# A change to a kernel

A Trainium2 kernel in raw Bass. Each change is traced through the code before it is run; then its result is given, and at the end why.

## The inputs

From the reference program:

~~~python
kernel_name = 'mk_adj_preln_d4_adj_r2_1e66c8'
~~~

The reference program's inputs, by name, type and shape:

~~~text
x: float32 [128, 64, 256]
adj: bool [128, 64, 64]
L0_gnn_Wq: float32 [256, 256]
L0_gnn_bq: float32 [256]
L0_gnn_Wk: float32 [256, 256]
L0_gnn_bk: float32 [256]
L0_gnn_Wv: float32 [256, 256]
L0_gnn_bv: float32 [256]
L0_gnn_Wo: float32 [256, 256]
L0_gnn_bo: float32 [256]
L1_gnn_Wq: float32 [256, 256]
L1_gnn_Wk: float32 [256, 256]
L1_gnn_Wv: float32 [256, 256]
L1_gnn_Wo: float32 [256, 256]
L1_gnn_bo: float32 [256]
L2_gnn_W: float32 [4, 256, 256]
L2_gnn_bW: float32 [4, 256]
L2_gnn_attn: float32 [4, 256, 256]
L2_gnn_A_w: float32 [256, 1024]
L2_gnn_fc_w: float32 [256, 256]
L2_gnn_g1_w: float32 [256, 256]
L2_gnn_g2_w: float32 [256, 256]
L2_gnn_gbias: float32 [256]
L3_gnn_map_w: float32 [256, 256]
L3_gnn_map_b: float32 [256]
L3_gnn_q_w: float32 [256, 256]
L3_gnn_q_b: float32 [256]
L3_gnn_k_w: float32 [256, 256]
L3_gnn_k_b: float32 [256]
L3_gnn_gcn_map_w: float32 [256, 256]
L3_gnn_gcn_map_b: float32 [256]
L3_gnn_gcn_W: float32 [32, 32]
~~~

## The kernel

This version passes the check below. Parts that the changes do not touch are left out, as marked.

~~~python
from contextlib import ExitStack
import math
import numpy as np
import concourse.bass as bass
from concourse import mybir
ALU = mybir.AluOpType
ACT = mybir.ActivationFunctionType
AX = mybir.AxisListType
F32 = mybir.dt.float32
F32R = mybir.dt.float32r
BF16 = mybir.dt.bfloat16
U8 = mybir.dt.uint8
P = 128
S = 64
D = 256
KC = D // P
PAIRS = 2
TOK = PAIRS * P
# ... lines 19 to 24 left out
BASE = 160
ROWS = BASE % LINE
HELD_BY_ROWS = (BASE + 64) % LINE
# ... lines 28 to 34 stand in the diff
        return ctx.enter_context(nc.sbuf_tensor(name, shape, dtype))
    pad = at // mybir.dt.size(dtype)
    flat = ctx.enter_context(nc.sbuf_tensor(name, [shape[0], pad + n], dtype, align_bytes=LINE))[:, pad:pad + n]
# ... lines 38 to 43 left out
        self.sem, self.per_group, self.base = sem, per_group, 0
# ... lines 45 to 47 left out
class Group:
    def __init__(self, reg, c):
        self.reg, self.c, self.slot = reg, c, c % 2
    def back(self, k):
        return Group(self.reg, self.c - k)
    def times(self, n):
        return self.c * n if self.reg is None else self.reg * (2 * n) + self.c * n
    def exists(self, groups):
        return self.reg is not None or 0 <= self.c < groups
def after(eng, signal, g, k=None, apart=None):
    k = signal.per_group if k is None else k
    c = g.c
    if g.reg is None and c >= signal.count:
        c, k = signal.count - 1, signal.per_group
    const = signal.base + signal.per_group * c + k
    if g.reg is not None:
        eng.wait_ge(signal.sem, g.reg * (2 * signal.per_group) + const)
        if apart is not None:
            eng.sem_inc(apart.waits_passed.sem, 1)
    elif c >= 0:
        eng.wait_ge(signal.sem, const)
def known(eng, signal, g, k=None, apart=None):
    if g.reg is None:
        after(eng, signal, g, k, apart)
def after_dma(eng, signals, g, apart=None):
    signal = signals[g.slot]
    const = signal.base + 8 * (g.c - g.slot) + 16
    if g.reg is None:
        if const > 0:
            eng.wait_ge(signal.sem, const)
    else:
        eng.wait_ge(signal.sem, g.reg * 16 + const)
        if apart is not None:
            eng.sem_inc(apart.waits_passed.sem, 1)
def run_steps(eng, step, groups, lag, ahead=0):
    head = (lag + 3) // 2 * 2
    body = (groups - head - ahead) // 2 * 2
    for s in range(head):
        step(Group(None, s))
    with eng.Fori(head // 2, (head + body) // 2) as i:
        step(Group(i, 0))
        step(Group(i, 1))
    for s in range(head + body, groups + lag):
        step(Group(None, s))
class Core:
    def __init__(self, nc, ctx, groups):
        self.nc, self.ctx, self.groups = nc, ctx, groups
# ... lines 95 to 97 left out
        self.ps = ctx.enter_context(nc.psum_tensor("banks", [P, 8, BANK], F32))
        self.x_res = tile(ctx, nc, "x_res", [P, 2, PAIRS, D], F32)
        self.y = tile(ctx, nc, "y", [P, 2, PAIRS, D], F32)
    def named_signal(self, name, per_group=1):
        if name not in self.signals:
            self.signals[name] = Signal(self.ctx.enter_context(self.nc.semaphore(name)), per_group)
# ... lines 104 to 110 left out
    def keep_busy(self, bank, n):
        for _ in range(n):
            self.nc.tensor.matmul(self.ps[:, bank, 0:P], self.ident, self.ident, start=True, stop=True)
# ... lines 114 to 126 left out
        self.sem = sem
# ... lines 128 to 134 left out
class LayerNorm:
    def __init__(self, core, ctx):
        nc = core.nc
        sb = lambda n, shape, dt=F32, at=HELD: tile(ctx, nc, f"ln_{n}", shape, dt, at)
        self.core, self.nc = core, nc
        self.ahead = 0
# ... lines 141 to 151 left out
        self.x_loaded, self.y_stored = d("x_loaded"), d("y_stored")
# ... lines 153 to 159 left out
        self.hT_hi_ready = s("hT_hi_ready")
        self.hT_lo_ready = s("hT_lo_ready")
        self.own_signals = [self.stats_ready, self.mean_var_ready, self.var_eps_ready, self.rstd_ready,
# ... lines 163 to 171 stand in the diff
    def group(self, g):
        if g.reg is None and not self.done <= g.c < GROUPS + self.ahead:
            return None
        return g
    def ready_f32(self, g):
        return self.next_f32 if g.reg is None and g.c >= GROUPS else self.want_f32
    def load(self, sp, g):
        after(sp, self.h_ready, g.back(2), apart=self.core)
        src, row = self.x_dram, g
        if g.reg is None and g.c >= GROUPS:
            src, row = self.next_dram, Group(None, g.c - GROUPS)
            after_dma(sp, self.y_stored, row)
        sp.dma_start(self.x[:, g.slot], tokens_of(src, row)).then_inc(self.x_loaded[g.slot].sem, 16)
    def statistics(self, dve, g, first):
# ... lines 186 to 189 left out
        after_dma(dve, self.x_loaded, g)
# ... lines 191 to 193 left out
    def variance(self, dve, g):
        nc, u = self.nc, g.slot
        after(dve, self.stats_ready, g, apart=self.core)
# ... lines 197 to 202 left out
        nc.vector.scalar_tensor_tensor(out=self.var_eps[:, u], in0=var, scalar=LN_EPS, in1=var, op0=ALU.add,
# ... lines 204 to 216 left out
    def apply(self, act, g):
        u = g.slot
        if g.reg is None:
            after_dma(act, self.x_loaded, g)
# ... lines 221 to 240 left out
    def evacuate_lo(self, dve, g, bank):
        u = g.slot
        after(dve, self.hT_hi_ready, g)
        self.nc.vector.tensor_tensor(self.hT_lo[:, u], self.core.ps[:, bank, :].rearrange("p (c t) -> p c t", c=KC),
                                     self.hT_hi[:, u], ALU.subtract).then_inc(self.hT_lo_ready.sem, 1)
# ... lines 246 to 252 left out
class EarlyLoads:
# ... lines 254 to 256 left out
    def issue(self, sp, g):
        if g.reg is None and self.FIRST <= g.c <= self.LAST:
            for dst, src in self.loads[g.c - self.FIRST::self.LAST - self.FIRST + 1]:
                sp.dma_start(dst, src).then_inc(self.loaded.sem, 16)
# ... lines 261 to 264 left out
def attention_layer(core, ln, tag, x_dram, y_dram, adj, matrices, biases, heads, static_mask, weights, loaded_early,
                    early, products=None, next_weights=None, following=None):
    nc, ps, groups = core.nc, core.ps, core.groups
    HD = D // heads
    HPC = P // HD
    NT = HPC // 2
    ROWS_OF_TILE = PAIRS * KC * 2
    BLOCKS = PAIRS * 2
    small_heads = NT == 2
# ... lines 274 to 276 left out
    with ctx:
        sb = lambda n, shape, dt=F32, at=HELD: tile(ctx, nc, f"{tag}_{n}", shape, dt, at)
        w_stage, w_hi, w_lo = weights.raw, weights.hi, weights.lo
        b_col = sb("b_col", [P, 3, KC])
# ... lines 281 to 294 left out
        if small_heads:
            oT = sb("oT", [P, 2, KC, TOK])
        oT_hi = sb("oT_hi", [P, 2, KC, TOK], F32R, ROWS)
        oT_lo = sb("oT_lo", [P, 2, KC, TOK], F32R, ROWS)
        x_res, y = core.x_res, core.y
# ... lines 300 to 302 left out
        x_res_loaded, adj_loaded, y_stored = d("x_res_loaded"), d("adj_loaded"), d("y_stored")
        allowed_ready = s("allowed_ready")
        mask_ready = s("mask_ready")
        q_in_psum, k_in_psum, v_in_psum = s("q_in_psum"), s("k_in_psum"), s("v_in_psum")
# ... lines 307 to 312 left out
        shifted_ready = s("shifted_ready" + sfx, NT)
# ... lines 314 to 318 left out
        oT_in_psum, oT_hi_ready, oT_lo_ready = s("oT_in_psum"), s("oT_hi_ready"), s("oT_lo_ready")
        proj_in_psum, x_bo_ready, y_ready = s("proj_in_psum"), s("x_bo_ready"), s("y_ready")
        used = ln.used + ["x_res_loaded", "adj_loaded", "y_stored", "mask_ready", "q_in_psum",
                          "k_in_psum", "v_in_psum", "q_ready", "k_bd_act_ready",
                          "v_act_ready", "v_dve_ready", "oT_in_psum", "oT_hi_ready", "oT_lo_ready", "proj_in_psum", "y_ready"]
# ... lines 324 to 327 left out
        used += [n + sfx for n in ("scores_in_psum", "smax_ready", "shifted_ready", "prob_ready",
                                   "probT_in_psum", "probT_ready", "rz_ready", "z_ready", "weighted_ready")]
        B_HT = 0
        B_OT = 6
        B_Q, B_K, B_V, B_PROJ = 1, 0 if small_heads else 2, 1, 3
        B_S = 2 if small_heads else 4
        B_PT = [4, 5] if small_heads else [2]
# ... lines 335 to 341 left out
        def heads_of_v(b, c):
            return ps[b * S:(b + 1) * S, B_V, :].rearrange("q (p n) -> q p n", p=PAIRS)[
# ... lines 344 to 346 left out
        g0 = Group(None, 0)
        if first:
            ln.done = 1
            matrix_loaded = [core.once(f"setup_matrix_{n}_" + tag) for n in range(4)]
# ... lines 351 to 356 stand in the diff
            if first:
                ln.load(sp, g0)
# ... lines 359 to 362 left out
            if bq is not None:
                for n, b in enumerate((bq, bk, bv)):
                    sp.dma_start(b_col[:, n], b).then_inc(w_loaded.sem, 16)
            sp.dma_start(bo_row[:], everywhere(bo)).then_inc(w_loaded.sem, 16)
            def step(g):
                gn = ln.group(g.back(-1))
                if g.reg is None and g.c == EarlyLoads.FIRST - 1:
                    after_dma(sp, y_stored, Group(None, -2))
                    after_dma(sp, y_stored, Group(None, -1))
                if gn is not None:
                    ln.load(sp, gn)
                if g.reg is None and g.c == EarlyLoads.FIRST:
# ... lines 375 to 381 left out
                if r.exists(groups):
                    after(sp, x_bo_ready, r.back(2), apart=core)
                    sp.dma_start(x_res[:, r.slot], tokens_of(x_dram, r)).then_inc(x_res_loaded[r.slot].sem, 16)
                e = g.back(3)
                if e.exists(groups):
                    after(sp, y_ready, e, apart=core)
                    sp.dma_start(tokens_of(y_dram, e), y[:, e.slot]).then_inc(y_stored[e.slot].sem, 16)
            run_steps(sp, step, groups, 3, ahead=2)
# ... lines 390 to 393 left out
        def _(pool):
            if first:
                pool.wait_ge(core.minus_half_ready.sem, 1)
                ln.root(pool, g0)
            pool.wait_ge(w_loaded.sem, 16 * n_loads)
# ... lines 399 to 405 stand in the diff
                                            ALU.subtract).then_inc(oT_lo_ready.sem, 1)
                if gn is not None:
# ... lines 408 to 415 left out
                if g.exists(groups):
                    after_dma(pool, adj_loaded, g, apart=core)
                    known(pool, scores_in_psum, g.back(2), apart=core)
                    if static_mask is None:
                        nc.gpsimd.tensor_scalar(mask[:, g.slot], adj_u8[:, g.slot], -1.0, MASKED,
                                                ALU.add, ALU.mult).then_inc(mask_ready.sem, 1)
                    else:
                        nc.gpsimd.tensor_scalar(allowed[:, g.slot], adj_u8[:, g.slot], -1.0, MASKED,
                                                ALU.add, ALU.mult).then_inc(allowed_ready.sem, 1)
# ... lines 425 to 429 left out
                if r.exists(groups):
                    after_dma(pool, x_res_loaded, r)
                    known(pool, y_ready, r.back(2))
                    nc.gpsimd.tensor_tensor(x_bo[:, r.slot], x_res[:, r.slot],
                                            bo_row[:].unsqueeze(1).to_broadcast([P, PAIRS, D]),
                                            ALU.add).then_inc(x_bo_ready.sem, 1)
            run_steps(pool, step, groups, 3 if small_heads else 2)
# ... lines 437 to 440 left out
        def _(act):
# ... lines 442 to 456 left out
            def step(g):
                gn = ln.group(g)
                e = g.back(3)
                if e.exists(groups):
                    known(act, proj_in_psum, e.back(2))
# ... lines 462 to 468 stand in the diff
                    else:
                        last = nc.scalar.activation(oT_hi[:, e.slot], ps[:, B_OT:B_OT + KC, 0:TOK], ACT.Copy)
                    last.then_inc(oT_hi_ready.sem, 1)
# ... lines 472 to 474 left out
                def exponential(t):
                    after(act, shifted_ready, c2, t + 1)
# ... lines 477 to 485 left out
                def evacuate_T(dst, bank, n):
                    if bq is None:
                        return nc.scalar.activation(dst[:, b1.slot], ps[:, bank, :].rearrange("p (c t) -> p c t", c=KC), ACT.Copy)
                    for c in range(KC):
                        last = nc.scalar.activation(dst[:, b1.slot, c], ps[:, bank, c * TOK:(c + 1) * TOK],
                                                    ACT.Identity, bias=b_col[:, n, c:c + 1], scale=1.0)
                    return last
                if not small_heads and c2.exists(groups):
# ... lines 494 to 496 left out
                if b1.exists(groups):
                    after(act, q_in_psum, b1)
                    known(act, scores_in_psum, b1.back(2))
                    evacuate_T(q, B_Q, 0).then_inc(q_ready.sem, 1)
                if small_heads and c2.exists(groups):
# ... lines 502 to 505 left out
                if small_heads and c2.exists(groups):
# ... lines 507 to 534 left out
        def _(dve):
            def rest_of_weight(n):
                dve.wait_ge(hi_split.sem, n + 1)
                nc.vector.tensor_tensor(w_lo[n], w_stage[:, n], w_hi[n],
                                        ALU.subtract).then_inc(lo_split.sem, 1)
# ... lines 540 to 552 left out
            def step(g):
                gn = ln.group(g)
                c2, b1, e = g.back(2), g.back(1), g.back(3)
                def softmax_shift(t):
# ... lines 557 to 561 left out
                    nc.vector.tensor_tensor(shifted[:, c2.slot, t].rearrange("q (a j) t -> q a j t", a=2), of_tile(t),
                                            top.unsqueeze(3).to_broadcast([P, 2, ROWS_OF_TILE // 2, S]),
                                            ALU.subtract).then_inc(shifted_ready.sem, 1)
                def split_oT():
                    after(dve, oT_hi_ready, e)
                    known(dve, proj_in_psum, e.back(2))
                    nc.vector.tensor_tensor(oT_lo[:, e.slot], ps[:, B_OT:B_OT + KC, 0:TOK],
                                            oT_hi[:, e.slot], ALU.subtract).then_inc(oT_lo_ready.sem, 1)
                def weights_of_rows(t):
                    after(dve, prob_ready, c2, t + 1)
                    known(dve, rz_ready, c2.back(2), t + 1)
                    nc.vector.reduce_sum(z[:, c2.slot, t], prob[:, c2.slot, t], AX.X).then_inc(z_ready.sem, 1)
# ... lines 574 to 579 stand in the diff
                        ln.statistics(dve, gn, first=True)
                    if prev is not None:
# ... lines 582 to 608 left out
                if following is not None and g.reg is None and g.c == groups + 2:
                    dve.wait_ge(early.loaded.sem, early.all)
                    for n in range(4):
                        dve.wait_ge(next_hi_split.sem, n + 1)
                        nc.vector.tensor_tensor(following.lo[n], following.raw[:, n], following.hi[n],
                                                ALU.subtract).then_inc(next_lo_split.sem, 1)
                if e.exists(groups):
                    after(dve, x_bo_ready, e)
                    after_dma(dve, y_stored, e.back(2))
                    after(dve, proj_in_psum, e)
                    nc.vector.tensor_tensor(y[:, e.slot], ps[:, B_PROJ, :].rearrange("q (p d) -> q p d", p=PAIRS),
                                            x_bo[:, e.slot], ALU.add).then_inc(y_ready.sem, 1)
# ... lines 621 to 626 left out
                if not small_heads and gn is not None:
# ... lines 628 to 633 left out
        def _(pe):
            pe.wait_ge(core.constants_ready.sem, 1)
            if first:
                for _ in range(WARM):
                    nc.tensor.matmul(ps[:, B_OT, 0:P], core.ident, core.ident, start=True, stop=True)
# ... lines 639 to 648 left out
            def project_T(n, src_hi, src_lo, bank):
                split_of(n)
                for oc in range(KC):
                    for c in range(KC):
                        last = mm3(nc, ps[:, bank, oc * TOK:(oc + 1) * TOK], weight(n), (src_hi, src_lo),
                                   c == 0, c == KC - 1,
                                   lambda w: w[:, c, oc * P:(oc + 1) * P], lambda a: a[:, c, :])
                return last
# ... lines 657 to 664 left out
            def step(g):
# ... lines 666 to 709 left out
                def queries():
                    known(pe, ln.hT_hi_ready, b1)
                    after(pe, v_act_ready, b1.back(1))
                    after(pe, ln.hT_lo_ready, b1)
                    known(pe, v_dve_ready, b1.back(1))
                    project_T(0, ln.hT_hi[:, b1.slot], ln.hT_lo[:, b1.slot], B_Q).then_inc(q_in_psum.sem, 1)
                def keys():
# ... lines 717 to 719 left out
                    project_T(1, ln.hT_hi[:, b1.slot], ln.hT_lo[:, b1.slot], B_K).then_inc(k_in_psum.sem, 1)
# ... lines 721 to 730 left out
                def project_out():
                    known(pe, oT_hi_ready, e)
                    known(pe, y_ready, e.back(1))
                    after(pe, oT_lo_ready, e)
                    if small_heads:
                        after(pe, shifted_ready, c2, 1)
                    project(3, oT_hi[:, e.slot], oT_lo[:, e.slot], B_PROJ).then_inc(proj_in_psum.sem, 1)
                def values(pairs):
                    if pairs[0] == 0:
                        after(pe, q_ready, b1)
                    last = project(2, ln.hT_hi[:, b1.slot], ln.hT_lo[:, b1.slot], B_V, pairs)
                    if pairs[-1] == PAIRS - 1:
                        last.then_inc(v_in_psum.sem, 1)
                if b1.exists(groups):
                    queries()
# ... lines 746 to 754 left out
                if b1.exists(groups):
                    keys()
# ... lines 757 to 763 stand in the diff
                    products.multiply(pe, (2, 3), early)
                if b1.exists(groups):
                    values((0, 1) if small_heads else (0,))
                if c2.exists(groups):
                    transpose_prob(0)
                if not small_heads and b1.exists(groups):
                    values((1,))
                if gn is not None:
                    known(pe, ln.hT_lo_ready, gn.back(1))
                    if small_heads:
                        after(pe, k_ready, b1)
                    ln.transpose(pe, gn, B_HT)
                if small_heads and c2.exists(groups):
                    transpose_prob(1)
                if EARLY_MASKS and b1.exists(groups):
                    known(pe, shifted_ready, c2, 1)
                    known(pe, mask_ready, b1)
                    if small_heads:
                        after(pe, y_ready, e)
                    for hp in range(EARLY_MASKS):
                        mask_bank(b1, hp)
                if c2.exists(groups):
# ... lines 786 to 788 left out
                    known(pe, oT_hi_ready, c2.back(1), apart=core)
                    known(pe, oT_lo_ready, c2.back(1), apart=core)
                    for t in range(NT):
                        after(pe, probT_ready, c2, t + 1, apart=core)
                        for p in range(PAIRS):
                            for b in range(2):
                                col = (2 * p + b) * S
                                for hp in range(HPC) if NT == 1 else (2 * t, 2 * t + 1):
                                    for c in range(KC):
                                        r = slice(c * S, (c + 1) * S)
                                        last = nc.tensor.matmul(
                                            ps[hp * HD:(hp + 1) * HD, B_OT + c, col:col + S], v[r, u, p, b, hp],
# ... lines 801 to 803 left out
                if products_in(g, 1):
                    products.multiply(pe, (4, 5), early)
            run_steps(pe, step, groups, 3)
            if products is not None:
                products.fold(pe)
            after(pe, ln.hT_lo_ready, Group(None, groups))
            core.keep_busy(B_HT, 13)
    core.end_layer(used)
def static_masks():
    sq = np.arange(S)
    r, f = sq // 8, sq % 8
# ... lines 815 to 831 left out
    core.ident_bf = tile(ctx, nc, "ident_bf", [P, P], BF16)
    core.static_mask = tile(ctx, nc, "static_mask", [P, ns], BF16)
    core.minus_half = tile(ctx, nc, "minus_half", [P, 16], F32)
    core.ident = c[:, 0:P]
    core.eye64 = c[:, P:P + S]
    core.not_eye64 = c[:, P + S:2 * P]
    core.waits_passed = core.once("waits_passed")
    core.constants_ready = core.once("constants_ready")
    core.minus_half_ready = core.once("minus_half_ready")
    loaded = core.once("constants_loaded")
    core.constants_loaded = loaded
# ... lines 843 to 850 left out
    core.load_constants, core.make_constants, core.make_minus_half = load, make, make_minus_half
class GatedGraphWeights:
    W_MAP, W_QT, W_KT, W_MAPT, W_GMAP = range(5)
    def __init__(self, core, ctx, square, w, b):
        self.core, self.square, self.w, self.b = core, square, w, b
        sb = lambda n, shape, dt=F32, at=HELD: tile(ctx, core.nc, f"l3_{n}", shape, dt, at)
        self.block_w = sb("block_w", [P, P])
        self.b_col = sb("b_col", [P, 4, KC])
# ... lines 859 to 868 left out
    def load(self, sp):
        HD = D // 8
        for i, name in enumerate(("map", "q", "k", "gmap")):
            sp.dma_start(self.b_col[:, i], self.b[name]).then_inc(self.loaded.sem, 16)
# ... lines 873 to 881 left out
    def fold(self, pe):
        nc, ps, w_stage, b_col, block_w = self.core.nc, self.core.ps, self.square.raw, self.b_col, self.block_w
# ... lines 884 to 893 left out
        for (i, bank), wt in zip(self.B_WIDE, (self.W_QT, self.W_KT)):
# ... lines 895 to 905 left out
        nc, ps, hi = self.core.nc, self.core.ps, self.square.hi
        for j, (i, bank) in enumerate(self.B_WIDE):
# ... lines 908 to 911 left out
    def split_lo(self, dve):
        nc, ps, hi, lo = self.core.nc, self.core.ps, self.square.hi, self.square.lo
        dve.wait_ge(self.folded.sem, 1)
        small = ps[:, self.B_SMALL, :]
        nc.vector.tensor_tensor(self.qk_bias[:], small[:, 0:2 * KC].rearrange("p (a c) -> p a c", a=2),
                                self.b_col[:, 1:3], ALU.add).then_inc(self.made.sem, 1)
        nc.vector.tensor_copy(self.sem_bias[:], small[:, D:2 * D]).then_inc(self.made.sem, 1)
        for j, (i, bank) in enumerate(self.B_WIDE):
            dve.wait_ge(self.hi_split.sem, j + 1)
            nc.vector.tensor_tensor(lo[i], ps[:, bank, :].rearrange("p (c n) -> p c n", c=KC), hi[i],
                                    ALU.subtract).then_inc(self.made.sem, 1)
        dve.wait_ge(self.hi_split.sem, 4)
        nc.vector.tensor_tensor(lo[2], self.square.raw[:, self.W_MAPT], hi[2], ALU.subtract).then_inc(self.made.sem, 1)
def gated_graph_layer(core, ln, x_dram, y_dram, adj, weights):
    nc, ps, groups = core.nc, core.ps, core.groups
# ... lines 927 to 929 left out
    NT = PAIRS
# ... lines 931 to 933 left out
    with ctx:
# ... lines 935 to 959 left out
        x_res, y = core.x_res, core.y
        s, d = core.named_signal, core.named_dma_signal
        x_res_loaded, adj_loaded, y_stored = d("x_res_loaded"), d("adj_loaded"), d("y_stored")
        mask_ready, keep_ready = s("mask_ready"), s("keep_ready")
        q_in_psum, k_in_psum, sem_in_psum, m_in_psum = s("q_in_psum"), s("k_in_psum"), s("v_in_psum"), s("m_in_psum")
# ... lines 965 to 972 left out
        shifted_ready = s("shifted_ready_of_2", 2)
# ... lines 974 to 980 left out
        o_in_psum, t_ready, y_ready = s("o_in_psum"), s("o_ready"), s("y_ready")
        used = ln.used + ["x_res_loaded", "adj_loaded", "y_stored", "mask_ready", "keep_ready", "q_in_psum", "k_in_psum",
# ... lines 983 to 986 left out
                          "probT_ready_of_2", "o_in_psum", "factor_steps", "o_ready", "y_ready"]
        B_HT = B_NT = B_K = 0
        B_M = B_SEM = 1
        B_S, B_Q, B_O = 2, 2, 6
        W = HPC * S
        preset = core.once("setup_preset_l3")
# ... lines 993 to 998 stand in the diff
        @block.sync
        def _(sp):
            def step(g):
                gn = ln.group(g.back(-1))
                if g.reg is None and g.c == EarlyLoads.FIRST - 1:
                    after_dma(sp, y_stored, Group(None, -2))
                    after_dma(sp, y_stored, Group(None, -1))
# ... lines 1006 to 1012 left out
                if r.exists(groups):
                    after(sp, y_ready, r.back(2), apart=core)
                    sp.dma_start(x_res[:, r.slot], tokens_of(x_dram, r)).then_inc(x_res_loaded[r.slot].sem, 16)
                e = g.back(3)
                if e.exists(groups):
                    after(sp, y_ready, e, apart=core)
                    sp.dma_start(tokens_of(y_dram, e), y[:, e.slot]).then_inc(y_stored[e.slot].sem, 16)
            run_steps(sp, step, groups, 3, ahead=2)
            for e in (groups - 2, groups - 1):
                after_dma(sp, y_stored, Group(None, e))
        @block.gpsimd
        def _(pool):
            nc.gpsimd.memset(v[:, :, :, :, :, HD:VW], 1.0).then_inc(preset.sem, 1)
            pool.wait_ge(core.constants_ready.sem, 1)
            def step(g):
# ... lines 1028 to 1031 left out
                if b1.exists(groups):
# ... lines 1033 to 1036 left out
                    nc.gpsimd.tensor_tensor(part16[:, u], m_sq[:, u, :, 0:16], m_sq[:, u, :, 16:32],
                                            ALU.add).then_inc(norm_parts.sem, 1)
                    after(pool, norm_parts, b1, 1)
                    nc.gpsimd.tensor_tensor(part8[:, u], part16[:, u, :, 0:8], part16[:, u, :, 8:16],
                                            ALU.add).then_inc(norm_parts.sem, 1)
                    after(pool, norm_parts, b1, 2)
                    nc.gpsimd.tensor_tensor(part4[:, u], part8[:, u, :, 0:4], part8[:, u, :, 4:8],
                                            ALU.add).then_inc(norm_parts.sem, 1)
                    after(pool, norm_parts, b1, 3)
                    nc.gpsimd.tensor_tensor(part2[:, u], part4[:, u, :, 0:2], part4[:, u, :, 2:4],
                                            ALU.add).then_inc(norm_parts.sem, 1)
                    after(pool, norm_parts, b1)
                    nc.gpsimd.tensor_tensor(norm_sq[:, u], part2[:, u, :, 0], part2[:, u, :, 1],
                                            ALU.add).then_inc(norm_sq_ready.sem, 1)
                    after(pool, norm_sq_ready, b1, apart=core)
                    nc.gpsimd.tensor_scalar(norm_cl[:, u], norm_sq[:, u], 1e-16, None, ALU.max).then_inc(norm_cl_ready.sem, 1)
                if c2.exists(groups):
                    after(pool, mask_ready, c2, apart=core)
                    known(pool, factor_steps, c2.back(2), apart=core)
                    nc.gpsimd.tensor_scalar(keep[:, c2.slot], mask[:, c2.slot, :, 0], 1.0 / MASKED, 1.0, ALU.mult,
                                            ALU.add).then_inc(keep_ready.sem, 1)
                if g.exists(groups):
                    after_dma(pool, adj_loaded, g)
# ... lines 1060 to 1063 left out
                if b1.exists(groups):
# ... lines 1065 to 1068 left out
                                            ALU.pow).then_inc(r_norm_ready.sem, 1)
                    after(pool, r_norm_ready, b1)
# ... lines 1071 to 1077 stand in the diff
                    nc.gpsimd.tensor_tensor(y[:, e.slot], t[:, e.slot], x_res[:, e.slot], ALU.add).then_inc(y_ready.sem, 1)
            run_steps(pool, step, groups, 3)
        @block.scalar
        def _(act):
            act.wait_ge(core.constants_ready.sem, 1)
            act.wait_ge(weights.made.sem, weights.MADE)
            def step(g):
                gn = ln.group(g)
                c2, b1 = g.back(2), g.back(1)
                def exponentials(i):
                    after(act, shifted_ready, c2, i + 1)
# ... lines 1089 to 1097 left out
                def with_bias(dst, bank, a):
                    for c in range(KC):
                        last = nc.scalar.activation(dst[:, b1.slot, c], ps[:, bank, c * TOK:(c + 1) * TOK], ACT.Identity,
# ... lines 1101 to 1108 left out
                if b1.exists(groups):
                    after(act, q_in_psum, b1)
                    known(act, scores_in_psum, b1.back(2))
                    with_bias(q, B_Q, 0).then_inc(q_ready.sem, 1)
# ... lines 1113 to 1126 left out
        def _(dve):
            dve.wait_ge(core.constants_ready.sem, 1)
            dve.wait_ge(weights.made.sem, weights.MADE)
            def step(g):
                gn = ln.group(g)
                c2, b1, e = g.back(2), g.back(1), g.back(3)
                def softmax_shift(i):
# ... lines 1134 to 1139 left out
                    nc.vector.tensor_tensor(by_bank(shifted[:, u, i]), of_tile(i, slice(0, W)),
                                            smax[:, u, i].rearrange("q (a j) -> q a j", a=2).unsqueeze(3).to_broadcast(
                                                [P, 2, HPC, S]), ALU.subtract).then_inc(shifted_ready.sem, 1)
# ... lines 1143 to 1150 left out
                def gate_output():
# ... lines 1152 to 1158 left out
                    nc.vector.tensor_tensor(den[:, u], o[:, :, :, HD], z[:, u], ALU.add).then_inc(factor_steps.sem, 1)
# ... lines 1160 to 1164 left out
                    for c in range(KC):
                        last = nc.vector.scalar_tensor_tensor(
                            out=t[:, u, :, c * P:(c + 1) * P].rearrange("q p (h e) -> q p h e", e=HD),
                            in0=o[:, c, :, 0:HD].rearrange("q (p h) e -> q p h e", p=PAIRS), scalar=0.0,
# ... lines 1169 to 1174 stand in the diff
                    of_heads = z[:, c2.slot].rearrange("q c (p i h) -> q i h p c", p=PAIRS, i=NT)[:, i]
                    nc.vector.reduce_sum(of_heads, prob[:, c2.slot, i].rearrange("q (h p c) t -> q h p c t", p=PAIRS, c=KC),
# ... lines 1177 to 1182 left out
                if b1.exists(groups):
                    known(dve, n_ready, b1.back(2))
                    after(dve, m_in_psum, b1)
                    nc.vector.tensor_tensor(m[:, b1.slot].rearrange("q (p h) e -> q p (h e)", p=PAIRS),
                                            ps[:, B_M, :].rearrange("q (p n) -> q p n", p=PAIRS),
                                            m_bias[:].unsqueeze(1).to_broadcast([P, PAIRS, D]), ALU.add).then_inc(m_ready.sem, 1)
# ... lines 1189 to 1199 left out
                if b1.exists(groups):
                    u = b1.slot
                    if b1.reg is None and b1.c == 0:
# ... lines 1203 to 1205 left out
                    for bb in range(2):
                        for c in range(KC):
                            r, cols = slice(bb * S, (bb + 1) * S), slice(c * P, (c + 1) * P)
                            last = nc.vector.tensor_tensor(
# ... lines 1210 to 1212 left out
                                sem_bias[r, cols].rearrange("q (h e) -> q h e", e=HD).unsqueeze(1).to_broadcast(
                                    [S, PAIRS, HPC, HD]), ALU.add)
# ... lines 1215 to 1220 left out
        def _(pe):
# ... lines 1222 to 1225 left out
            def project_T(i, g, bank):
                for oc in range(KC):
                    for c in range(KC):
                        last = mm3(nc, ps[:, bank, oc * TOK:(oc + 1) * TOK], weight(i), (ln.hT_hi[:, g.slot], ln.hT_lo[:, g.slot]),
                                   c == 0, c == KC - 1, lambda a: a[:, c, oc * P:(oc + 1) * P], lambda a: a[:, c, :])
                return last
# ... lines 1232 to 1261 left out
            def cosines(c2, b1):
                known(pe, nT_ready, c2, apart=core)
                after(pe, shifted_ready, c2, apart=core)
                after(pe, q_ready, b1, apart=core)
                by_head(W, nT, nT, True, c2.slot, cos_in_psum)
            def transpose_linked(c2, i):
                after(pe, linked_ready, c2, i + 1)
                known(pe, t_ready, c2.back(1))
# ... lines 1270 to 1273 left out
            def attend(e):
# ... lines 1275 to 1277 left out
                known(pe, t_ready, e.back(1), apart=core)
# ... lines 1279 to 1285 left out
                                                        linkedT[r, u, hp // 2, hp % 2 * PAIRS + p, bb * S:(bb + 1) * S],
                                                        v[r, u, p, bb, hp], start=True, stop=True, skip_group_check=True)
                last.then_inc(o_in_psum.sem, 1)
# ... lines 1289 to 1294 stand in the diff
                    attend(e)
                if b1.exists(groups):
                    known(pe, ln.hT_hi_ready, b1)
# ... lines 1298 to 1303 stand in the diff
                    nn = n[:, c2.slot].rearrange("q (p h) e -> q p (h e)", p=PAIRS)
                    for c in range(KC):
                        for p in range(PAIRS):
                            last = nc.tensor.transpose(ps[:, B_NT, c * TOK + p * P:c * TOK + (p + 1) * P],
# ... lines 1308 to 1315 stand in the diff
                    cosines(c2, b1)
                if b1.exists(groups):
# ... lines 1318 to 1327 left out
class GraphAttentionWeights:
    def __init__(self, core, ctx, w):
# ... lines 1330 to 1347 left out
        self.b_col = sb("b_col", [P, CH])
# ... lines 1349 to 1352 left out
        self.bank = lambda k: (4, 5, 6, 7, 1, 2)[k % 6]
# ... lines 1354 to 1358 left out
        self.core = core
        self.b_placed = core.once("setup_b_placed_l2")
        self.attn_wb_in_psum, self.attn_wb_ready = core.once("setup_attn_wb_psum_l2"), core.once("setup_attn_wb_l2")
        self.loads = ([(by_head(self.attn, h), by_head(rows(w["attn"]), h)) for h in range(H)]
                      + [(by_head(self.wb, h)[:, :, 0:D], by_head(rows(w["W"]), h)) for h in range(H)]
                      + [(self.sq[:, i], rows(w[name])) for i, name in enumerate(("fcT", "g1T", "g2T"))]
                      + [(self.wh_bias[:, 0:H * D], everywhere(w["b"])), (self.b_col[:], w["b_col"]),
# ... lines 1366 to 1370 left out
    def place_bias(self, dve, loaded_early):
        dve.wait_ge(loaded_early.loaded.sem, loaded_early.all)
        self.core.nc.vector.tensor_copy(self.wb[:, :, D], self.b_col[:]).then_inc(self.b_placed.sem, 1)
    def multiply(self, pe, chunks, loaded_early):
        nc, ps = self.core.nc, self.core.ps
# ... lines 1376 to 1392 left out
        nc, ps, H, CH = self.core.nc, self.core.ps, self.H, self.CH
# ... lines 1394 to 1408 left out
        nc, ps, CH, HD = self.core.nc, self.core.ps, self.CH, self.H * D
# ... lines 1410 to 1420 left out
    def split_lo(self, dve):
        nc, ps, H, CH, HD = self.core.nc, self.core.ps, self.H, self.CH, self.H * D
        dve.wait_ge(self.sq_split.sem, 1)
        nc.vector.tensor_tensor(self.sq_lo[:], self.sq[:], self.sq_hi[:], ALU.subtract)
        for k in range(CH):
# ... lines 1426 to 1429 left out
            nc.vector.tensor_tensor(self.wh_w_lo[:, jc, HD + h:HD + h + 1], src[:, D:D + 1],
                                    self.wh_w_hi[:, jc, HD + h:HD + h + 1], ALU.subtract).then_inc(self.g_used.sem, 1)
# ... lines 1432 to 1447 left out
def graph_attention_layer(core, ln, x_dram, y_dram, adjT, weights, loaded_early, next_weights):
    nc, ps, groups = core.nc, core.ps, core.groups
# ... lines 1450 to 1454 left out
    with ctx:
# ... lines 1456 to 1476 left out
        x_res, y = core.x_res, core.y
        s, d = core.named_signal, core.named_dma_signal
        x_res_loaded, adj_loaded, y_stored = d("x_res_loaded"), d("adj_loaded"), d("y_stored")
# ... lines 1480 to 1489 left out
        yT_in_psum, y_ready = s("proj_in_psum"), s("y_ready")
# ... lines 1491 to 1497 left out
        B_GATE, B_S = 3, 4
# ... lines 1499 to 1512 left out
        def _(sp):
            def step(g):
# ... lines 1515 to 1529 left out
                if r.exists(groups):
                    after(sp, y_ready, r.back(2), apart=core)
                    sp.dma_start(x_res[:, r.slot], tokens_of(x_dram, r)).then_inc(x_res_loaded[r.slot].sem, 16)
                e = g.back(3)
                if e.exists(groups):
                    after(sp, y_ready, e, apart=core)
                    sp.dma_start(tokens_of(y_dram, e), y[:, e.slot]).then_inc(y_stored[e.slot].sem, 16)
# ... lines 1537 to 1617 left out
        def _(dve):
            def step(g):
                gn = ln.group(g)
                c2, b1, e = g.back(2), g.back(1), g.back(3)
                def evacuate_g(h):
# ... lines 1623 to 1625 left out
                    nc.vector.tensor_tensor(gT[:, h], halves(B_G[h]), v_col[:, h].unsqueeze(2).to_broadcast([P, KC, TOK]),
                                            ALU.add).then_inc(g_ready.sem, 1)
                def evacuate_wh(i):
# ... lines 1629 to 1634 left out
                    nc.vector.tensor_tensor(wh[:, p, c0:c0 + n], ps[:, B_WH[i], 0:n], wh_bias[:, c0:c0 + n],
                                            ALU.add).then_inc(wh_ready.sem, 1)
                def split_hp(i):
# ... lines 1638 to 1640 left out
                    nc.vector.scalar_tensor_tensor(
                        out=in_cat(cat_lo, i), in0=of_two_heads(i), scalar=0.0,
                        in1=in_cat(cat_hi, i), op0=ALU.max, op1=ALU.subtract).then_inc(cat_lo_ready.sem, 1)
# ... lines 1644 to 1671 left out
                if e.exists(groups):
# ... lines 1673 to 1675 left out
                    nc.vector.tensor_tensor(y[:, e.slot], ps[:, B_YT, :].rearrange("q (p d) -> q p d", p=PAIRS),
                                            x_res[:, e.slot], ALU.add).then_inc(y_ready.sem, 1)
# ... lines 1678 to 1698 left out
                if c2.exists(groups):
                    known(dve, gate_in_psum, c2.back(1))
                    for c in range(KC):
                        after(dve, ha_hi_ready, c2, c + 1)
                        nc.vector.tensor_tensor(ha_lo[:, c], ha(c), ha_hi[:, c], ALU.subtract).then_inc(ha_lo_ready.sem, 1)
                if b1.exists(groups):
                    after(dve, hf_hi_ready, b1)
                    known(dve, gate_in_psum, b1.back(2))
                    nc.vector.tensor_tensor(hf_lo[:, b1.slot], halves(B_HF), hf_hi[:, b1.slot],
                                            ALU.subtract).then_inc(hf_lo_ready.sem, 1)
# ... lines 1709 to 1712 left out
        def _(pe):
            def step(g):
# ... lines 1715 to 1793 left out
                if e.exists(groups):
                    if not b1.exists(groups):
                        after(pe, wh_ready, Group(None, groups - 1))
                        core.keep_busy(B_G[0], 4 if c2.exists(groups) else 13)
                    after(pe, blend_steps, e)
                    known(pe, ln.hT_lo_ready, e.back(-2))
# ... lines 1800 to 1807 left out
                if c2.exists(groups):
                    known(pe, wh_ready, c2)
                    if not b1.exists(groups):
                        core.keep_busy(B_G[0], 4)
# ... lines 1812 to 1817 left out
                if gn is not None:
                    known(pe, y_ready, gn.back(3))
                    ln.transpose(pe, gn, B_HT)
                if c2.exists(groups):
                    if first_products(g.back(1)):
                        pe.wait_ge(aw_lo_ready.sem, 1)
                    if not b1.exists(groups):
                        core.keep_busy(B_G[0], 9)
# ... lines 1826 to 1841 left out
            core.keep_busy(B_G[0], 9)
    core.end_layer(used)
def build(nc, a, out):
    hidden = [nc.dram_tensor(f"hidden_{i}", (GROUPS * TOK, D), F32, kind="Internal").ap() for i in range(3)]
    x = [a["x"]] + hidden + [out]
    with ExitStack() as ctx:
        core = Core(nc, ctx, GROUPS)
        place_constants(core, ctx, a["constants"])
        ln = LayerNorm(core, ctx)
        square = SquareWeights(core, ctx, "square", 5)
        last = GatedGraphWeights(core, ctx, square, {k: a["L3_w_" + k] for k in ("map", "qT", "kT", "mapT", "gmap", "gcn_WT")},
                                 {k: a["L3_b_" + k] for k in ("map", "q", "k", "gmap", "map_row")})
# ... lines 1854 to 1860 stand in the diff
                            SquareWeights(core, l0, "l0", 4), None, l1_loads, following=square)
# ... lines 1862 to 1873 stand in the diff
    T = lambda w: np.ascontiguousarray(w.T)
    col = lambda b: np.ascontiguousarray(b.reshape(-1, P).T)
# ... lines 1876 to 1906 left out
~~~

## The check

Each version is built for the chip and then run in the instruction-level simulator with its race detector on. The run must end, and the outputs must be finite and agree with the reference within bounds. A version can fail by a data race, a semaphore race, a deadlock, NaN or inf, wrong values, a read of memory that it has not written, or a refusal by the build. The simulator fills memory that was never written with NaN and refuses most reads of bytes that still belong to an earlier tile. The race detector takes semaphore waits and drains, with what follows from them, as order. Queue order serves between TensorE's matmuls and transposes, except in the row-tile case below; on another engine it does not order a compute instruction's write after an earlier compute instruction's read, whatever the distance. It also counts as data races, when nothing orders them, two engines on one PSUM bank and 32-partition quadrant, reads included; two matmuls from different row tiles of one tiling mode into one bank and quadrant; and two Pool instructions in which different Q7 cores both read or both write the same 16 partitions, the cores being counted from each operand's start partition. A wait on an engine's compute instruction covers its earlier compute instructions. Most reads of SBUF or PSUM bytes last written under another tensor's name are refused, padding included.

## Change 1, to the kernel above

~~~diff
--- before.py
+++ after.py
@@ -28,7 +28,6 @@
 MOVED_BY_ROWS = (BASE + 192) % LINE
 HELD, MOVED = 0, 192
 GROUPS = 32
-AHEAD = 1
 def tile(ctx, nc, name, shape, dtype=F32, at=HELD):
     n = math.prod(shape[1:])
     if n < P:
@@ -163,9 +162,9 @@
                             self.shift_ready, self.h_ready, self.hT_in_psum, self.hT_hi_ready, self.hT_lo_ready]
         self.used = ["x_loaded", "ln_stats_ready", "ln_mean_var_ready", "ln_var_eps_ready", "ln_rstd_ready",
                      "ln_shift_ready", "ln_h_ready", "hT_in_psum", "hT_hi_ready", "hT_lo_ready"]
-    def start_layer(self, x_dram, want_f32, next_dram, next_f32):
+    def start_layer(self, x_dram, want_f32, next_dram, next_f32, ahead):
         self.done = self.ahead
-        self.ahead = 0 if next_dram is None else AHEAD
+        self.ahead = ahead
         self.x_dram, self.want_f32, self.next_dram, self.next_f32 = x_dram, want_f32, next_dram, next_f32
         for signal in self.own_signals:
             signal.count = GROUPS + self.ahead
@@ -351,6 +350,8 @@
         n_loads -= 4 if first else 0
         def products_in(g, k):
             return products is not None and g.reg is None and g.c == groups + k
+        def in_tail(g):
+            return g.reg is None and g.c > groups
         block = ctx.enter_context(nc.Block())
         @block.sync
         def _(sp):
@@ -399,7 +400,7 @@
             def step(g):
                 gn = ln.group(g)
                 c2, e = g.back(2), g.back(3)
-                if small_heads and e.exists(groups):
+                if small_heads and e.exists(groups) and not in_tail(g):
                     after(pool, oT_hi_ready, e)
                     known(pool, proj_in_psum, e.back(2))
                     nc.gpsimd.tensor_tensor(oT_lo[:, e.slot], oT[:, e.slot], oT_hi[:, e.slot],
@@ -462,7 +463,7 @@
                     known(act, oT_lo_ready, e.back(2))
                     after(act, oT_in_psum, e)
                     if small_heads:
-                        for dst in (oT_hi, oT):
+                        for dst in (oT_hi,) if in_tail(g) else (oT_hi, oT):
                             for c in range(KC):
                                 last = nc.scalar.activation(dst[:, e.slot, c], ps[:, B_OT + c, 0:TOK],
                                                             ACT.Identity, bias=b_col[:, 2, c:c + 1], scale=1.0)
@@ -574,6 +575,14 @@
                     after(dve, z_ready, c2, t + 1)
                     known(dve, weighted_ready, c2.back(2), t + 1)
                     nc.vector.reciprocal(rz[:, c2.slot, t], z[:, c2.slot, t]).then_inc(rz_ready.sem, 1)
+                if small_heads and in_tail(g) and e.exists(groups):
+                    after(dve, oT_hi_ready, e)
+                    after(dve, oT_lo_ready, e.back(1))
+                    for c in range(KC):
+                        last = nc.vector.scalar_tensor_tensor(
+                            out=oT_lo[:, e.slot, c], in0=ps[:, B_OT + c, 0:TOK], scalar=b_col[:, 2, c:c + 1],
+                            in1=oT_hi[:, e.slot, c], op0=ALU.add, op1=ALU.subtract)
+                    last.then_inc(oT_lo_ready.sem, 1)
                 if small_heads:
                     prev = ln.group(g.back(1))
                     if gn is not None:
@@ -757,7 +766,7 @@
                 if small_heads and not b1.exists(groups) and e.exists(groups):
                     after(pe, v_act_ready, c2)
                     after(pe, v_dve_ready, c2)
-                    core.keep_busy(B_V, 9 if c2.exists(groups) else 13)
+                    core.keep_busy(B_V, 4 if c2.exists(groups) else 7)
                 if e.exists(groups):
                     project_out()
                 if products_in(g, 1):
@@ -993,6 +1002,8 @@
         def of_tile(i, cols):
             banks = slice(B_S + 2 * i, B_S + 2 * i + 2)
             return ps[:, banks, cols].rearrange("q a (j t) -> q a j t", t=S)
+        def is_last(e):
+            return e.reg is None and e.c == groups - 1
         def by_bank(a):
             return a.rearrange("q (a j) t -> q a j t", a=2)
         block = ctx.enter_context(nc.Block())
@@ -1071,7 +1082,7 @@
                     known(pool, nT_in_psum, b1.back(2))
                     nc.gpsimd.tensor_tensor(n[:, u], m[:, u], r_norm[:, u].unsqueeze(2).to_broadcast([P, PAIRS * heads, HD]),
                                             ALU.mult).then_inc(n_ready.sem, 1)
-                if e.exists(groups):
+                if e.exists(groups) and not is_last(e):
                     after_dma(pool, x_res_loaded, e)
                     after_dma(pool, y_stored, e.back(2))
                     after(pool, t_ready, e)
@@ -1169,6 +1180,12 @@
                             in1=factor[:, u, c].rearrange("q (p h) -> q p h", p=PAIRS).unsqueeze(3).to_broadcast([P, PAIRS, HPC, HD]),
                             op0=ALU.max, op1=ALU.mult)
                     last.then_inc(t_ready.sem, 1)
+                    if is_last(e):
+                        after_dma(dve, x_res_loaded, e)
+                        after_dma(dve, y_stored, e.back(2))
+                        after(dve, y_ready, e.back(1))
+                        after(dve, t_ready, e)
+                        nc.vector.tensor_tensor(y[:, u], t[:, u], x_res[:, u], ALU.add).then_inc(y_ready.sem, 1)
                 def sum_of_prob(i):
                     after(dve, prob_ready, c2, i + 1)
                     known(dve, factor_steps, c2.back(2))
@@ -1289,6 +1306,9 @@
             def step(g):
                 gn = ln.group(g)
                 c2, b1, e = g.back(2), g.back(1), g.back(3)
+                def queries():
+                    after(pe, shifted_ready, c2, 1)
+                    project_T(0, b1, B_Q).then_inc(q_in_psum.sem, 1)
                 if c2.exists(groups):
                     scores(c2)
                 if e.exists(groups):
@@ -1298,6 +1318,9 @@
                     known(pe, sem_ready, b1.back(1))
                     after(pe, ln.hT_lo_ready, b1)
                     project(2, b1, B_M).then_inc(m_in_psum.sem, 1)
+                q_early = g.reg is None and g.c == 2
+                if q_early:
+                    queries()
                 if c2.exists(groups):
                     after(pe, n_ready, c2)
                     known(pe, ln.hT_lo_ready, c2.back(-1))
@@ -1308,8 +1331,8 @@
                                                        nn[:, p, c * P:(c + 1) * P], core.ident)
                     last.then_inc(nT_in_psum.sem, 1)
                 if b1.exists(groups):
-                    after(pe, shifted_ready, c2, 1)
-                    project_T(0, b1, B_Q).then_inc(q_in_psum.sem, 1)
+                    if not q_early:
+                        queries()
                     after(pe, nT_ready, c2)
                     project_T(1, b1, B_K).then_inc(k_in_psum.sem, 1)
                 if c2.exists(groups):
@@ -1854,7 +1877,7 @@
         l1_matrices = (a["L1_Wq"], a["L1_Wk"], a["L1_Wv"], a["L1_Wo"])
         l1_loads = EarlyLoads(core, "early_l1", [(square.raw[:, n], rows(w)) for n, w in enumerate(l1_matrices)])
         with ExitStack() as l0:
-            ln.start_layer(x[0], False, x[1], False)
+            ln.start_layer(x[0], False, x[1], False, 2)
             attention_layer(core, ln, "l0", x[0], x[1], a["adj"],
                             (a["L0_WqT"], a["L0_WkT"], a["L0_WvT"], a["L0_WoT"]),
                             (a["L0_bq"], a["L0_bk"], a["L0_bv"], a["L0_bo"]), 8, core.static_mask,
@@ -1862,12 +1885,12 @@
         with ExitStack() as l2:
             graph_weights = GraphAttentionWeights(core, l2, {k[3:]: v for k, v in a.items() if k.startswith("L2_")})
             l2_loads = EarlyLoads(core, "early_l2", graph_weights.loads + last.loads)
-            ln.start_layer(x[1], False, x[2], True)
+            ln.start_layer(x[1], False, x[2], True, 1)
             attention_layer(core, ln, "l1", x[1], x[2], a["adj"], l1_matrices,
                             (None, None, None, a["L1_bo"]), 4, None, square, l1_loads, l2_loads, graph_weights, last)
-            ln.start_layer(x[2], True, x[3], False)
+            ln.start_layer(x[2], True, x[3], False, 1)
             graph_attention_layer(core, ln, x[2], x[3], a["adjT"], graph_weights, l2_loads, last)
-        ln.start_layer(x[3], False, None, False)
+        ln.start_layer(x[3], False, None, False, 0)
         gated_graph_layer(core, ln, x[3], x[4], a["adj"], last)
 def layout(t):
     n = {k: np.ascontiguousarray(v) for k, v in t.items()}
~~~

### Trace

1. Hunks in diff order:
- `AHEAD` goes; `start_layer` takes `ahead`, which sets `own_signals` counts.
- `in_tail(g)`: unrolled steps with g.c > 32, that is 33 and 34.
- Pool skips its `oT_lo` subtract in those steps (layer 0, small heads).
- ACT skips writing `oT` there.
- DVE makes `oT_lo` there from PSUM banks 6 and 7, `b_col` and `oT_hi`.
- `keep_busy(B_V, …)` runs 4 or 7 matmuls in place of 9 or 13.
- Gated layer: `is_last`; Pool skips y of group 31, and DVE computes it.
- Gated PE: `queries()` is moved forward at step 2 (bank 2).
- `start_layer` calls: ahead = 2, 1, 1, 0.

2. Loads with ahead = 2 in layer 0. SP has head 6 and body (32-6-2)//2*2 = 24, so its loop covers steps 6 to 29 and steps 30 to 34 are unrolled. Step 31 loads c = 32 and step 32 loads c = 33. For c = 33, `h_ready` of 31 is waited for, `row` is Group(None, 1), and `after_dma(sp, y_stored, row)` waits for base + 8*(1-1)+16 on slot 1. Row 1 of the hidden tensor was stored at step 4, so the data is in DRAM. x slot 1 was freed by h of 31. The load closes.

3. Do both early groups survive into layer 1? Group 32 sits in slot 0 and 33 in slot 1, the slots of layer 1's groups 0 and 1. `self.done = self.ahead` gives 2, so `group` returns None for 0 and 1 and layer 1 loads from c = 2 at SP step 1. The base update in `end_layer` is left out; a base that grows by 32 per layer puts group 1 at 34, which is the total count. The printed lines show nothing against it.

4. DVE `oT_lo`, e = 30 at step 33 and e = 31 at step 34. `after(dve, oT_hi_ready, e)` orders ACT's reads of banks 6 and 7 and its write of `oT_hi`. `after(dve, oT_lo_ready, e.back(1))` orders the increment after Pool's 29, then after DVE's own 30, so the counter has one writer at a time. Overwriting slot 0 at e = 30 needs the projection of 28 to be over; DVE waited for `proj_in_psum` of 28 at its step 31 for y. For e = 31, the projection of 29 was waited for at step 32. Both close.

5. Would PE overwrite banks 6 and 7 under DVE's read? At step 33 PE attends c2 = 31, after `known(pe, oT_lo_ready, c2.back(1), apart=core)`, which is 30. At step 34 c2 = 32 does not exist. Closed. The operands are one PSUM tensor, one SBUF tensor and a `[P,1]` fp32 scalar, so at most one tensor input from PSUM, as the Trainium skill's PSUM page demands. The arithmetic is (ps + bias) - hi, matching `oT - oT_hi`. ACT's skipped `oT` has no reader left for 30 and 31.

6. Deadlock from the new DVE waits? Step 33 waits for ACT's `oT_hi` of 30, which needs PE's attend at step 32, which needs the probabilities of c2 = 30 from step 32 work. ACT places `oT_hi` at the head of its step 33. No printed edge returns to DVE's step 33.

7. `keep_busy(B_V, …)` only loses matmuls; its waits stay. It writes bank 1 after `v_act_ready` and `v_dve_ready`, clamped to 31. Harmless.

8. Transposes for the second early group. PE runs steps 32, 33 and 34 unrolled. At step 32 gn = 32 and `ln.transpose(pe, gn, B_HT)` writes bank 0. At step 33 gn = 33: PE waits for `hT_lo_ready` of 32, then `k_ready` clamped to 31, and writes bank 0 again with group 33. At step 34 gn is None, because 34 < 34 fails. Group 33's image in bank 0 must then be read by ACT for `hT_hi` and by DVE in `evacuate_lo`, which reads `self.core.ps[:, bank, :]`.

9. What does PE do to bank 0 next? After `run_steps`, `products` is None in layer 0 and the code is `after(pe, ln.hT_lo_ready, Group(None, groups))` followed by `core.keep_busy(B_HT, 13)`. That is c = 32 against a count of 34, so no clamp; the wait is base + 33. It was the last early group with ahead = 1. With ahead = 2 the last is 33 at base + 34, and this wait does not reach it; PE already met 32 at step 33. The 13 matmuls then write `ps[:, 0, 0:P]`, the very bank holding group 33.

10. Is the missing wait supplied by another? PE's step 34 waits are in the `keep_busy` guard (`v_act_ready`, `v_dve_ready` of 31) and `project_out`: `oT_hi_ready` 31, `y_ready` 30, `oT_lo_ready` 31, `shifted_ready` clamped to 31. The latest DVE instruction among them is `oT_lo` of 31, at the top of DVE's step 34. If `evacuate_lo` of 33 stands in DVE step 33, that wait covers it; if it stands after `oT_lo` in step 34, nothing does.

11. Where does `evacuate_lo` stand for small heads? The calling lines, among 582 to 608, are left out. What is printed: after the new `oT_lo` block comes `if small_heads: prev = ln.group(g.back(1))`, `ln.statistics(dve, gn, first=True)`, then `if prev is not None:`. Work on the previous group in this step must be something still undone for it. PE already transposed that group at the previous step, which needs statistics, variance and h finished, so the DVE stage left is the `hT_lo` subtract. `if not small_heads and gn is not None:` at the end of the step is a separate branch for the other layer. So at step 34 prev = 33, and its `evacuate_lo` follows `oT_lo` of 31.

12. On that order, PE's bank 0 writes and DVE's bank 0 read of group 33 have no order between them; the same bank and quadrants count as a race, and the read data could also be replaced. With ahead = 1, prev = 32 at step 33 was awaited by the final wait. ACT's `hT_hi` read of 33 is likely covered through `oT_hi` of 31, though its line is left out.

13. Gated layer, y of 31 on DVE at step 34: `x_res_loaded`, `y_stored` of 29, `y_ready` of 30 (Pool's) and `t_ready` of 31 are awaited, so x_res, y slot 1, t and the counter are ordered. SP's store waits for `y_ready` of 31, now from DVE. Pool's step 33 does not wait for DVE's step 34. Closed.

14. Early `queries()` at step 2: c2 = 0 and b1 = 1. `after(pe, ln.hT_lo_ready, b1)` was passed just above, and `shifted_ready` of 0, part 1, frees banks 2 and 3 before bank 2 is written. Cosines still wait for `q_ready` of b1. A cycle would need DVE's shift of group 0 to hang on the n transposes; the printed lines show no such edge.

15. Weighing: the tail, gated and query moves close. The final `hT_lo_ready` wait in layer 0 stays at group 32 while bank 0 now also carries 33. With the evacuation on the `prev` branch, `keep_busy(B_HT, 13)` is unordered with DVE's read. The remaining doubt is the unseen body of that branch. The forecast is a data race on PSUM bank 0 at the end of layer 0.

Verdict before the run: it fails with a data race (chance of passing: 27 in 100).

### Result

The version failed with a data race.

~~~text
PsumBankConflict: PSUM bank conflict (core 0): PE WRITE(banks) and the earlier DVE READ(banks) both use PSUM bank 0, partitions 0-31, and nothing orders them: the earlier instruction is DVE instruction #600 and engine PE is only synchronized with DVE instructions through #599.
Prior Instruction I-1098 : DVE TensorTensor wait:S[hT_hi_ready]>=34 out=[dt.float32r@ln_hT_lo_set+552:[[1064, 128], [1, 512]]] in=[dt.float32@banks_set:[[4096, 128], [1, 512]], dt.float32r@ln_hT_hi_set+552:[[1064, 128], [1, 512]]] op=AluOpType.subtract  update:S[hT_lo_ready]++1
Current Instruction I-2456 :  PE Matmult wait:S[hT_lo_ready]>=33 out=[dt.float32@banks_set:[[4096, 128], [1, 128]]] in=[dt.float32@constants_sb_set+48:[[688, 128], [1, 128]], dt.float32@constants_sb_set+48:[[688, 128], [1, 128]]] start_tensor_calc=True stop_tensor_calc=True tile_size=(128, 128) tile_position=(0, 0) 
~~~

## Trying a fix

Steps 9 and 12 found this fault. Matmult I-2456 is the first of `core.keep_busy(B_HT, 13)`, and its `hT_lo_ready` >= 33 covers group 32. TensorTensor I-1098, DVE #600, reads bank 0 for group 33 and brings the count to 34. The wait must follow `ln.ahead`.

~~~diff
--- before.py
+++ after.py
@@ -816,5 +816,5 @@
             if products is not None:
                 products.fold(pe)
-            after(pe, ln.hT_lo_ready, Group(None, groups))
+            after(pe, ln.hT_lo_ready, Group(None, groups + ln.ahead - 1))
             core.keep_busy(B_HT, 13)
     core.end_layer(used)
~~~

In layer 0 the wait becomes c = 33, count 34, reached by the reported subtract; in layer 1 it stays c = 32. The subtract itself waits for `hT_hi_ready` >= 34, so ACT's work on group 33 is ordered as well. PE has already issued that group's transposes, so no cycle appears. The remaining risk is a later fault at layer 1's start, where two groups are done, or in the gated layer, whose lines are partly left out. Chance of passing: 80 in 100.

The patched version passed the check.

The pass confirms that PE's closing wait was the fault. The patch cures it by real order; the patched version was not run on a chip. It gives up the overlap of layer 0's 13 closing matmuls with the `hT_lo` subtract of group 33, and changes nothing in layer 1, where ahead is 1. The printed code shows no second place to mend. That this wait also covers ACT's read of bank 0 follows from the subtract's own wait on `hT_hi_ready`.

## Why change 1 failed

The closing wait, or another wait before it, has to reach the last reader of the bank that is written next, counted from how many groups were prefetched. With ahead 1 the last early group was group 32, so the old line awaited exactly that reader.

The rule comes from the check and the Trainium skill's PSUM page: TensorE writing and VectorE reading one bank and quadrant unordered may collide. On a chip an overlap raises the collision error and returns wrong data, and an earlier PE write destroys columns 0 to 127 of group 33's image. The failing version was not run on a chip, so whether the two overlap in time there is not shown.

The trace in hindsight. The forecast was right, by the right cause. Steps 8 to 10 decided it, and they hold: group 33's image stays in bank 0 while PE's final wait stops one group short.

Step 11 inferred `evacuate_lo` under `if prev is not None:` from left-out lines. The result settles that PE's waits do not cover it, though its step is not printed. Step 12's remark that ACT's read of group 33 is likely covered through `oT_hi` of 31 leaned on a left-out line; the repaired wait covers it through DVE's own wait on `hT_hi_ready`. Steps 3, 6 and 14 also leaned on left-out lines; the patched version keeps those parts and passes in the simulator.

To carry over. When a change raises how many groups are prefetched past a loop, recompute every closing wait that names the last group as a constant, and check that it, or another wait, reaches the final reader of the PSUM bank written next.
